# A change to a kernel

A Trainium2 kernel in raw Bass. Each change is traced through the code before it is run; then its result is given, and at the end why.

## The inputs

From the reference program:

~~~python
kernel_name = 'mk_adaln_ffn_d1_seqx_r4_e41378'
_drawn_inputs = setup_inputs
def setup_inputs(seed: int=0):
    np.random.seed(seed)
    _w = jnp.asarray
    def _rec_inputs():
        import jax
        import jax.numpy as jnp
        _rk = jax.random.key(seed)
        x = -7.109e-05 + 0.9999 * jax.random.normal(jax.random.fold_in(_rk, 1), (128, 64, 1024), jnp.float32)
        _lenS = 64 - jax.random.randint(jax.random.fold_in(_rk, 7), (128,), 0, max(1, 64 // 4) + 1, jnp.int32)
        _lenS2 = 64 - jax.random.randint(jax.random.fold_in(_rk, 8), (128,), 0, max(1, 64 // 4) + 1, jnp.int32)
        itok_B_0_15 = jax.random.randint(jax.random.fold_in(_rk, 11), (128,), 0, 16, jnp.int32)
        return (x, itok_B_0_15)
    x, itok_B_0_15 = _rec_inputs()
    def _L0_cond_setup():
        import jax, jax.numpy as jnp
        import numpy as np
        NUM_CONDITIONS = 16
        IN_CH = 64
        OUT_CH = 64
        B = 64
        T = 1024
        key = jax.random.key(seed)
        k_x, k_w, k_c = jax.random.split(key, 3)
        x = jax.random.normal(k_x, (B, IN_CH, T), dtype=jnp.float32)
        bound = float(np.sqrt(6.0 / IN_CH))
        weights = jax.random.uniform(k_w, (NUM_CONDITIONS, IN_CH, OUT_CH), dtype=jnp.float32, minval=-bound, maxval=bound)
        condition = jax.random.randint(k_c, (B,), 0, NUM_CONDITIONS, dtype=jnp.int64)
        return {'x': x, 'weights': weights, 'condition': condition}
    _L0_cond_all = _L0_cond_setup()
    _L0_cond_in = {k: v for k, v in _L0_cond_all.items() if k in ('weights',)}
    del _L0_cond_all
    def _L0_ffn_setup():
        import jax, jax.numpy as jnp
        import numpy as np
        FP8_MAX = 448.0
        EPS = 1e-12
        key = jax.random.key(seed)
        k1, k2 = jax.random.split(key)
        x = jax.random.normal(k1, (4, 512, 1024), dtype=jnp.float32)
        weight = jax.random.normal(k2, (1024, 1024), dtype=jnp.float32) * 0.02
        bias = jnp.zeros((1024,), dtype=jnp.float32)
        return {'x': x, 'weight': weight, 'bias': bias}
    _L0_ffn_all = _L0_ffn_setup()
    _L0_ffn_in = {k: v for k, v in _L0_ffn_all.items() if k in ('weight', 'bias')}
    del _L0_ffn_all
    return {'x': x, 'itok_B_0_15': itok_B_0_15, 'L0_cond_weights': _L0_cond_in['weights'], 'L0_ffn_weight': _L0_ffn_in['weight'], 'L0_ffn_bias': _L0_ffn_in['bias']}
def setup_inputs(seed=0):
    import zlib
    import numpy as np
    out = dict(_drawn_inputs(seed))
    spreads = {'L0_ffn_bias': (0.0, 0.1)}
    factors = {}
    for name, (base, spread) in spreads.items():
        noise = np.random.default_rng([zlib.crc32(name.encode()), seed]).standard_normal(out[name].shape)
        drawn = base * np.exp(spread * noise) if base else spread * noise
        out[name] = jnp.asarray(drawn.astype(out[name].dtype))
    for name, factor in factors.items():
        out[name] = (out[name] * factor).astype(out[name].dtype)
    return out
~~~

## The kernel

This version passes the check below.

~~~python
import concourse.bass as bass
from concourse import mybir
from contextlib import ExitStack
F32 = mybir.dt.float32
F16 = mybir.dt.float16
I16 = mybir.dt.int16
I32 = mybir.dt.int32
ALU = mybir.AluOpType
ACT = mybir.ActivationFunctionType
AX_X = mybir.AxisListType.X
P = 128
BANK = 512
Q_MAX = 448.0
EPS = 1e-12
RING = 8
SELS = 4
SLOTS = 48
TRANSIT = 5
HOLD = 6
LAG = 3
def adaln_ffn_kernel(nc: bass.Bass, x, cond, cond_w, ffn_wt, ffn_b, out):
    B, C, T = x.shape
    D = C
    NCOND = cond_w.shape[1] // D
    _, O = ffn_wt.shape
    PAIRS = B * C // P
    TC = T // P
    HALVES = O // BANK
    TURNS = PAIRS // RING
    GROUPS = PAIRS // SELS
    assert 2 * C == P and NCOND * D == T and T == 2 * BANK and O == HALVES * BANK and TC == 8 and PAIRS == 64
    x_rows = x.rearrange("b c t -> (b c) t")
    out_rows = out.rearrange("b c t -> (b c) t")
    LAST = PAIRS - RING
    IN_PSUM = (PAIRS - 3, PAIRS - 2, PAIRS - 1)
    spilled = [12 + 5 * k // 2 for k in range(16)]
    kept = [p for p in range(LAST) if p not in spilled]
    N_SPILL = len(spilled)
    assert len(kept) == SLOTS - RING
    W_AT = SLOTS - TC
    W_FREE = 42
    W_SCALE_AT = 32
    def w_max_at(c):
        return 12 + 2 * c
    def w_clip_at(c):
        return 38 + c
    def place_first():
        free = [(0, slot, None) for slot in range(RING, W_AT)]
        free += [(W_FREE + c, W_AT + c, PAIRS + c) for c in range(TC)]
        slot_of, before = {}, {}
        for p in range(LAST):
            taken = min((f for f in free if f[0] <= p), key=lambda f: f[:2])
            free.remove(taken)
            slot_of[p], before[p] = taken[1:]
            if p in spilled:
                free.append((p + HOLD, taken[1], p))
        return slot_of, before
    slot_of, before = place_first()
    def y_slot(p):
        return slot_of[p] if p < LAST else p % RING
    N_PSUM = len(IN_PSUM)
    order = list(IN_PSUM) + list(range(LAST, PAIRS - N_PSUM)) + kept + spilled
    FIRST_BACK = PAIRS - N_SPILL
    def after_store(j):
        return 5 * j // 2
    def x_slot2(n):
        if n < N_PSUM:
            return order[n] % RING
        if n >= LAST:
            return x_slot2(n - 16)
        return SLOTS if n == N_PSUM else y_slot2(n - 1)
    def y_slot2(n):
        return x_slot2(after_store(n - FIRST_BACK)) if n >= FIRST_BACK else y_slot(order[n])
    def x_count(p):
        return p // RING + (p % RING > 0)
    LAST_PARTS = [slice(0, BANK), slice(BANK, BANK + BANK // 2), slice(BANK + BANK // 2, O)]
    FIRST_PIECES = [(0, 2), (2, 4), (4, TC)]
    with ExitStack() as ctx:
        def sb(name, shape, dt):
            return ctx.enter_context(nc.sbuf_tensor(name, shape, dt))
        def sem(name):
            return ctx.enter_context(nc.semaphore(name))
        slots = sb("slots", [P, SLOTS + 1, T], F32)
        w_qt = sb("w_qt", [P, TC, O], F16)
        bias = sb("bias", [P, O], F32)
        w_sel = sb("w_sel", [P, SELS, P], F32)
        x_q = sb("x_q", [P, 2, T], I16)
        cond_in = sb("cond_in", [1, B], I32)
        w_max = sb("w_max", [P, TC], F32)
        y_max = sb("y_max", [P, PAIRS + 1], F32)
        part_max = sb("part_max", [P, 2], F32)
        all_max = sb("all_max", [P, 2], F32)
        scale = sb("scale", [P, 2], F32)
        scal = sb("scal", [P, 3], F32)
        y_dram = nc.dram_tensor("y_dram", [N_SPILL * P, T], F32)
        w_all = slots[:, SLOTS, :].rearrange("p (k d) -> p k d", k=NCOND)
        consts = x_q[:, :, :].rearrange("p b t -> p (b t)").bitcast(F32)
        ident = consts[:, 0:P]
        ones = consts[:, P:2 * P]
        cond_raw = consts[0:1, 2 * P:2 * P + B].bitcast(I32)
        diags = [consts[:, (3 + k) * P:(4 + k) * P] for k in range(2)]
        def w_raw(c):
            return slots[:, W_AT + c, :]
        def w_int(c):
            return w_qt[:, c, :].bitcast(I16)
        ps_y = ctx.enter_context(nc.psum_tensor("ps_y", [P, 2, T], F32))
        ps_o = ctx.enter_context(nc.psum_tensor("ps_o", [P, 2, O], F32))
        last_quarter = ps_y[:, 0, 0:BANK // 2]
        max_rows = ps_o[:, 0, 0:P]
        unread = ps_o[:, 0, BANK:]
        def y_at(p):
            return ps_o[:, 1, :] if p == IN_PSUM[0] else ps_y[:, p % 2, :]
        s_cond = sem("cond_ready")
        s_wcond = sem("cond_w_loaded")
        s_wload = [sem(f"w_loaded{c}") for c in range(TC)]
        s_xload = [sem(f"x_loaded{r}") for r in range(RING)]
        s_spill = [sem(f"y_spilled{r}") for r in range(TRANSIT)]
        s_xback = [sem(f"x_loaded_again{r}") for r in range(RING)]
        s_yback = [sem(f"y_back{r}") for r in range(4)]
        s_stored = [sem(f"out_stored{r}") for r in range(RING)]
        s_zero = sem("consts_zeroed")
        s_ones = sem("ones_ready")
        s_const = sem("consts_ready")
        s_sel = sem("w_sel_ready")
        s_bias = sem("bias_loaded")
        s_chain = sem("dve_chain")
        s_diag = sem("max_on_diagonal")
        s_rows = sem("max_in_all_rows")
        s_scal = sem("scales_ready")
        s_wint = sem("w_rounded")
        s_wclip = sem("w_clipped")
        s_round = sem("y_rounded")
        s_biased = sem("x_plus_bias_ready")
        s_xq = sem("x_q_ready")
        s_xhalf = {p: [sem(f"x{p}_loaded{h}") for h in range(2)] for p in (0, PAIRS - 1)}
        s_yfirst = sem("last_y_first_half_done")
        s_rfirst = sem("first_pieces_rounded")
        s_xqfirst = sem("first_pieces_of_x_q_ready")
        s_warm = sem("array_kept_busy")
        s_y = sem("y_done")
        s_yred = sem("y_reduced")
        s_ycopy = sem("y_copied")
        s_main = sem("product_done")
        s_fin = sem("out_ready")
        block = ctx.enter_context(nc.Block())
        @block.sync
        def _(sp):
            def load_x(p):
                if p in s_xhalf:
                    for h in range(2):
                        half_t = slice(h * BANK, (h + 1) * BANK)
                        sp.dma_start(slots[:, p % RING, half_t], x_rows[p * P:(p + 1) * P, half_t]
                                     ).then_inc(s_xhalf[p][h], 16)
                    return
                sp.dma_start(slots[:, p % RING, :], x_rows[p * P:(p + 1) * P, :]).then_inc(s_xload[p % RING], 16)
            def spill(p):
                sp.wait_ge(s_ycopy, 2 + p + 1)
                j = spilled.index(p)
                sp.dma_start(y_dram[j * P:(j + 1) * P, :], slots[:, y_slot(p), :]).then_inc(s_spill[j % TRANSIT], 16)
            sp.dma_start(slots[:, SLOTS, :], cond_w).then_inc(s_wcond, 16)
            for p in range(RING):
                load_x(p)
            for p in range(LAST):
                sp.wait_ge(s_y, RING + p + 1)
                load_x(p + RING)
                if p - 1 in spilled:
                    spill(p - 1)
                if p % 2 == 0 and p // 2 < TC:
                    c = p // 2
                    sp.dma_start(w_raw(c), ffn_wt[c * P:(c + 1) * P, :]).then_inc(s_wload[c], 16)
                if p == LAST - 1:
                    sp.dma_start(bias[:, :], ffn_b.rearrange("(a o) -> a o", a=1).broadcast_to([P, O])
                                 ).then_inc(s_bias, 16)
            def load_again(n):
                if n == N_PSUM:
                    sp.wait_ge(s_sel, PAIRS)
                elif n >= LAST:
                    sp.wait_ge(s_stored[n % RING], 16 * (n // RING - 1))
                else:
                    sp.wait_ge(s_round, n)
                sp.dma_start(slots[:, x_slot2(n), :], x_rows[order[n] * P:(order[n] + 1) * P, :]
                             ).then_inc(s_xback[n % RING], 16)
            def store(n):
                sp.wait_ge(s_fin, 2 + n + 1)
                sp.dma_start(out_rows[order[n] * P:(order[n] + 1) * P, :], slots[:, x_slot2(n), :]
                             ).then_inc(s_stored[n % RING], 16)
            def y_back(j):
                m = after_store(j)
                sp.wait_ge(s_stored[m % RING], 16 * (m // RING + 1))
                sp.dma_start(slots[:, x_slot2(m), :], y_dram[j * P:(j + 1) * P, :]).then_inc(s_yback[j % 4], 16)
            load_again(N_PSUM)
            for n in range(PAIRS - 1):
                if N_PSUM < n + 3 < PAIRS:
                    load_again(n + 3)
                store(n)
                for j in range(N_SPILL):
                    if after_store(j) == n - LAG:
                        y_back(j)
            for k, part in enumerate(LAST_PARTS):
                sp.wait_ge(s_fin, 2 + PAIRS + k)
                sp.dma_start(out_rows[order[PAIRS - 1] * P:(order[PAIRS - 1] + 1) * P, part],
                             slots[:, x_slot2(PAIRS - 1), part]).then_inc(s_stored[RING - 1], 16)
            for r in range(RING):
                sp.wait_ge(s_stored[r], 16 * (TURNS + (r == RING - 1) * (len(LAST_PARTS) - 1)))
        @block.gpsimd
        def _(pool):
            pool.memset(ones, 1.0).then_inc(s_ones, 1)
            pool.memset(w_sel[:, :, :], 0.0).then_inc(s_zero, 1)
            pool.memset(ident, 0.0).then_inc(s_zero, 1)
            pool.wait_ge(s_zero, 2)
            pool.affine_select(out=ident, in_=ident, compare_op=ALU.not_equal, fill=1.0, base=0,
                               pattern=[[-1, P]], channel_multiplier=1).then_inc(s_const, 1)
            def select(group, first=False):
                for q in range(SELS):
                    if q % 2 == 0:
                        _, idx = nc.values_load_multi_w_load_instructions(
                            cond_in[0:1, bass.ds((group * SELS + q) * 2, 4)], engines=[mybir.EngineType.Pool],
                            min_val=0, max_val=NCOND - 1,
                            skip_runtime_bounds_check_because="cond_in is clamped to the table's range")
                    if first and q == 0:
                        pool.wait_ge(s_wcond, 16)
                    pool.wait_ge(s_y, group * SELS + (RING - SELS + q + 1))
                    for h in range(2):
                        last = pool.tensor_copy(w_sel[h * C:(h + 1) * C, q, h * D:(h + 1) * D],
                                                w_all[h * C:(h + 1) * C, bass.ds(idx[2 * (q % 2) + h], 1), :]
                                                .rearrange("p a d -> p (a d)"))
                    last.then_inc(s_sel, 1)
            def round_w(c):
                pool.wait_ge(s_wint, 1 + c)
                pool.tensor_scalar(w_int(c), w_raw(c), scal[:, 0:1], 0.0, ALU.mult, ALU.add).then_inc(s_wint, 1)
            pool.wait_ge(s_const, 1)
            pool.wait_ge(s_cond, 17)
            select(0, first=True)
            with pool.Fori(1, 9) as group:
                select(group)
            pool.sem_inc(s_wint, 1)
            pool.wait_ge(s_scal, 1)
            pool.wait_ge(s_sel, 9 * SELS)
            for c in range(3):
                round_w(c)
            pool.wait_ge(s_wint, 1 + 3)
            select(9)
            pool.wait_ge(s_sel, 10 * SELS)
            for c in range(3, 6):
                round_w(c)
            pool.wait_ge(s_wint, 1 + 6)
            select(10)
            pool.wait_ge(s_sel, 11 * SELS)
            for c in range(6, TC):
                round_w(c)
            pool.wait_ge(s_wint, 1 + TC)
            with pool.Fori(11, GROUPS) as group:
                select(group)
        @block.tensor
        def _(pe):
            pe.sem_inc(s_y, RING)
            pe.sem_inc(s_main, 2)
            def spread_max(col):
                pe.wait_ge(s_ones, 1)
                pe.wait_ge(s_diag, col + 1)
                pe.matmul(max_rows, ones, diags[col], start=True, stop=True).then_inc(s_rows, 1)
            def keep_busy(count):
                for _ in range(count):
                    last = pe.matmul(unread, w_qt[:, 0, 0:P], w_qt[:, 0, BANK:], start=True, stop=True)
                return last
            def y_of(p):
                pe.wait_ge(s_sel, p + 1)
                if p not in IN_PSUM:
                    pe.wait_ge(s_ycopy, p + 1)
                elif p > IN_PSUM[0]:
                    pe.wait_ge(s_ycopy, 2 + IN_PSUM[0])
                if p not in s_xhalf:
                    pe.wait_ge(s_xload[p % RING], 16 * x_count(p))
                for c in range(TC):
                    if p in s_xhalf and c % (TC // 2) == 0:
                        pe.wait_ge(s_xhalf[p][c // (TC // 2)], 16)
                    last = pe.matmul(y_at(p)[:, c * P:(c + 1) * P], slots[:, p % RING, c * P:(c + 1) * P],
                                     w_sel[:, p % SELS, :], start=True, stop=True)
                    if p == PAIRS - 1 and c == TC // 2 - 1:
                        last.then_inc(s_yfirst, 1)
                last.then_inc(s_y, 1)
            pe.wait_ge(s_const, 1)
            pe.wait_ge(s_ones, 1)
            for _ in range(8):
                pe.matmul(unread[:, 0:P], ident, ones, start=True, stop=True)
            for p in range(PAIRS - 1):
                if p == W_SCALE_AT:
                    spread_max(0)
                y_of(p)
            pe.wait_ge(s_wclip, TC)
            y_of(PAIRS - 1)
            keep_busy(5)
            spread_max(1)
            keep_busy(8).then_inc(s_warm, 1)
            def product_half(buf, n, c):
                half_out = slice(n * BANK, (n + 1) * BANK)
                return pe.matmul(ps_o[:, buf, half_out], x_q[:, buf, c * P:(c + 1) * P].bitcast(F16),
                                 w_qt[:, c, half_out], start=(c == 0), stop=(c == TC - 1))
            def product_waits(turn, r):
                pe.wait_ge(s_fin, turn * RING + (r + 1))
                pe.wait_ge(s_xq, turn * RING + (r + 1))
            def product(turn, r):
                product_waits(turn, r)
                for c in range(TC):
                    for n in range(HALVES):
                        last = product_half(r % 2, n, c)
                last.then_inc(s_main, 1)
            pe.wait_ge(s_warm, 1)
            for c in range(TC):
                for k, (first, end) in enumerate(FIRST_PIECES):
                    if c == first and end < TC:
                        pe.wait_ge(s_xqfirst, k + 1)
                    if c == first and end == TC:
                        pe.wait_ge(s_xq, 1)
                for n in range(HALVES):
                    last = product_half(0, n, c)
            last.then_inc(s_main, 1)
            for r in range(1, RING):
                product(0, r)
            with pe.Fori(1, TURNS - 1) as turn:
                for r in range(RING):
                    product(turn, r)
            for r in range(RING - 1):
                product(TURNS - 1, r)
            product_waits(TURNS - 1, RING - 1)
            for c in range(TC):
                last = product_half((RING - 1) % 2, 0, c)
            last.then_inc(s_main, 1)
            for part, bank in zip(LAST_PARTS[1:], (ps_o[:, 1, LAST_PARTS[1]], last_quarter)):
                for c in range(TC):
                    last = pe.matmul(bank, x_q[:, 1, c * P:(c + 1) * P].bitcast(F16),
                                     w_qt[:, c, part], start=(c == 0), stop=(c == TC - 1))
                last.then_inc(s_main, 1)
        @block.scalar
        def _(act):
            act.dma_start(cond_raw, cond.rearrange("(a b) -> a b", a=1)).then_inc(s_cond, 16)
            act.sem_inc(s_ycopy, 2)
            for p in range(IN_PSUM[0]):
                slot = y_slot(p)
                gone = before.get(p)
                if gone in spilled:
                    j = spilled.index(gone)
                    act.wait_ge(s_spill[j % TRANSIT], 16 * (j // TRANSIT + 1))
                    act.wait_ge(s_yred, 2 + gone + 1)
                elif gone is not None:
                    act.wait_ge(s_wint, 1 + gone - PAIRS + 1)
                act.wait_ge(s_y, RING + p + 1)
                act.activation(slots[:, slot, :], ps_y[:, p % 2, :], ACT.Copy).then_inc(s_ycopy, 1)
            def round_y(n, y):
                act.wait_ge(s_main, n + 1)
                act.activation(x_q[:, n % 2, :], y, ACT.Copy, scale=scal[:, 1:2]).then_inc(s_round, 1)
            act.wait_ge(s_scal, 2)
            for n in range(PAIRS):
                if n == 0:
                    for first, end in FIRST_PIECES:
                        piece = slice(first * P, end * P)
                        act.activation(x_q[:, 0, piece], y_at(order[0])[:, piece], ACT.Copy, scale=scal[:, 1:2]
                                       ).then_inc(s_round if end == TC else s_rfirst, 1)
                elif n < N_PSUM:
                    round_y(n, y_at(order[n]))
                else:
                    if n >= FIRST_BACK:
                        j = n - FIRST_BACK
                        act.wait_ge(s_yback[j % 4], 16 * (j // 4 + 1))
                    round_y(n, slots[:, y_slot2(n), :])
        @block.vector
        def _(dve):
            done = [0]
            def link(ins):
                done[0] += 1
                ins.then_inc(s_chain, 1)
                dve.wait_ge(s_chain, done[0])
            def scales(col):
                dve.wait_ge(s_rows, col + 1)
                link(dve.tensor_reduce(all_max[:, col:col + 1], max_rows, axis=AX_X, op=ALU.max))
                link(dve.tensor_scalar(scale[:, col:col + 1], all_max[:, col:col + 1], 1.0 / Q_MAX, EPS,
                                       ALU.mult, ALU.max))
                dve.reciprocal(scal[:, col:col + 1], scale[:, col:col + 1]).then_inc(s_scal, 1)
            dve.sem_inc(s_yred, 2)
            dve.sem_inc(s_fin, 2)
            dve.wait_ge(s_cond, 16)
            dve.tensor_scalar(cond_in[:, :], cond_raw, 0.0, float(NCOND - 1), ALU.max, ALU.min).then_inc(s_cond, 1)
            def reduce_y(p, y):
                dve.tensor_reduce(y_max[:, p:p + 1], y, axis=AX_X, op=ALU.max, apply_absolute_value=True
                                  ).then_inc(s_yred, 1)
            for p in range(IN_PSUM[0]):
                dve.wait_ge(s_ycopy, 2 + p + 1)
                reduce_y(p, slots[:, y_slot(p), :])
                for c in range(TC):
                    if w_max_at(c) == p:
                        dve.wait_ge(s_wload[c], 16)
                        link(dve.tensor_reduce(w_max[:, c:c + 1], w_raw(c), axis=AX_X, op=ALU.max,
                                               apply_absolute_value=True))
                if p == w_max_at(TC):
                    link(dve.tensor_reduce(part_max[:, 0:1], w_max[:, :], axis=AX_X, op=ALU.max))
                    dve.wait_ge(s_const, 1)
                    dve.tensor_scalar(diags[0], ident, part_max[:, 0:1], None, ALU.mult).then_inc(s_diag, 1)
                if p == W_SCALE_AT - 1:
                    scales(0)
                for c in range(TC):
                    if w_clip_at(c) == p:
                        dve.wait_ge(s_wint, 1 + c + 1)
                        dve.tensor_scalar(w_qt[:, c, :], w_int(c), -Q_MAX, Q_MAX, ALU.max, ALU.min
                                          ).then_inc(s_wclip, 1)
            for p in IN_PSUM[:-1]:
                dve.wait_ge(s_y, RING + p + 1)
                reduce_y(p, y_at(p))
            p = IN_PSUM[-1]
            for h in range(2):
                if h == 0:
                    dve.wait_ge(s_yfirst, 1)
                else:
                    dve.wait_ge(s_y, RING + p + 1)
                dve.tensor_reduce(y_max[:, p + h:p + h + 1], y_at(p)[:, h * BANK:(h + 1) * BANK], axis=AX_X,
                                  op=ALU.max, apply_absolute_value=True).then_inc(s_yred, 1)
            dve.wait_ge(s_yred, 2 + PAIRS + 1)
            link(dve.tensor_reduce(part_max[:, 1:2], y_max[:, :], axis=AX_X, op=ALU.max))
            dve.tensor_scalar(diags[1], ident, part_max[:, 1:2], None, ALU.mult).then_inc(s_diag, 1)
            scales(1)
            dve.tensor_tensor(scal[:, 2:3], scale[:, 0:1], scale[:, 1:2], ALU.mult).then_inc(s_scal, 1)
            dve.wait_ge(s_scal, 3)
            def clip(n):
                dve.wait_ge(s_round, n + 1)
                dve.tensor_scalar(x_q[:, n % 2, :].bitcast(F16), x_q[:, n % 2, :], -Q_MAX, Q_MAX, ALU.max, ALU.min
                                  ).then_inc(s_xq, 1)
            def add_bias(n):
                if n >= N_PSUM:
                    dve.wait_ge(s_xback[n % RING], 16 * (n // RING + (n % RING >= N_PSUM)))
                xn = slots[:, x_slot2(n), :]
                dve.tensor_tensor(xn, xn, bias[:, :], ALU.add).then_inc(s_biased, 1)
            def finish(n, part=slice(0, O), more=0, product=None):
                dve.wait_ge(s_main, n + 3 + more)
                dve.wait_ge(s_biased, n + 1)
                xn = slots[:, x_slot2(n), part]
                product = ps_o[:, n % 2, part] if product is None else product
                dve.scalar_tensor_tensor(xn, product, scal[:, 2:3], xn, ALU.mult, ALU.add).then_inc(s_fin, 1)
            for k, (first, end) in enumerate(FIRST_PIECES):
                piece = slice(first * P, end * P)
                if end == TC:
                    dve.wait_ge(s_round, 1)
                else:
                    dve.wait_ge(s_rfirst, k + 1)
                dve.tensor_scalar(x_q[:, 0, piece].bitcast(F16), x_q[:, 0, piece], -Q_MAX, Q_MAX, ALU.max, ALU.min
                                  ).then_inc(s_xq if end == TC else s_xqfirst, 1)
            clip(1)
            dve.wait_ge(s_bias, 16)
            add_bias(0)
            for n in range(PAIRS - 2):
                finish(n)
                clip(n + 2)
                add_bias(n + 1)
            add_bias(PAIRS - 1)
            finish(PAIRS - 2)
            for k, part in enumerate(LAST_PARTS):
                finish(PAIRS - 1, part, k, last_quarter if k == 2 else None)
def kernel(x, itok_B_0_15, L0_cond_weights, L0_ffn_weight, L0_ffn_bias):
    import numpy as np
    import concourse.bacc as bacc
    from concourse.bass_utils import run_bass_kernel_spmd
    by_c = np.asarray(L0_cond_weights).transpose(1, 0, 2).reshape(L0_cond_weights.shape[1], -1)
    inputs = {"x": x, "cond": itok_B_0_15, "cond_w": np.concatenate([by_c, by_c]),
              "ffn_wt": np.asarray(L0_ffn_weight).T, "ffn_b": L0_ffn_bias}
    nc = bacc.Bacc("TRN2", target_bir_lowering=False, num_devices=1, dynamic_dma_scratch_size=512)
    arrays, args = {}, []
    for name, a in inputs.items():
        a = np.ascontiguousarray(a)
        arrays[f"in_{name}"] = a
        args.append(nc.dram_tensor(f"in_{name}", a.shape, mybir.dt.from_np(a.dtype), kind="ExternalInput").ap())
    out = nc.dram_tensor("out", arrays["in_x"].shape, F32, kind="ExternalOutput").ap()
    adaln_ffn_kernel(nc, *args, out)
    result = run_bass_kernel_spmd(nc, [arrays], core_ids=[0])
    return result.results[0]["out"]
~~~

## The check

Each version is built for the chip and then run in the instruction-level simulator with its race detector on. The run must end, and the outputs must be finite and agree with the reference within bounds. A version can fail by a data race, a semaphore race, a deadlock, NaN or inf, wrong values, a read of memory that it has not written, or a refusal by the build. The simulator fills memory that was never written with NaN and refuses most reads of bytes that still belong to an earlier tile.

## Change 1, to the kernel above

~~~diff
--- before.py
+++ after.py
@@ -18,7 +18,7 @@
 TRANSIT = 5
 HOLD = 6
 LAG = 3
-def adaln_ffn_kernel(nc: bass.Bass, x, cond, cond_w, ffn_wt, ffn_b, out):
+def adaln_ffn_kernel(nc: bass.Bass, x, x_half, cond, cond_w, ffn_wt, ffn_b, out):
     B, C, T = x.shape
     D = C
     NCOND = cond_w.shape[1] // D
@@ -27,13 +27,13 @@
     TC = T // P
     HALVES = O // BANK
     TURNS = PAIRS // RING
-    GROUPS = PAIRS // SELS
     assert 2 * C == P and NCOND * D == T and T == 2 * BANK and O == HALVES * BANK and TC == 8 and PAIRS == 64
     x_rows = x.rearrange("b c t -> (b c) t")
     out_rows = out.rearrange("b c t -> (b c) t")
     LAST = PAIRS - RING
     IN_PSUM = (PAIRS - 3, PAIRS - 2, PAIRS - 1)
     spilled = [12 + 5 * k // 2 for k in range(16)]
+    rows_first = spilled[2:14:2]
     kept = [p for p in range(LAST) if p not in spilled]
     N_SPILL = len(spilled)
     assert len(kept) == SLOTS - RING
@@ -61,16 +61,21 @@
     N_PSUM = len(IN_PSUM)
     order = list(IN_PSUM) + list(range(LAST, PAIRS - N_PSUM)) + kept + spilled
     FIRST_BACK = PAIRS - N_SPILL
+    row_steps = [FIRST_BACK + spilled.index(p) for p in rows_first]
+    EARLY = 4
     def after_store(j):
         return 5 * j // 2
     def x_slot2(n):
         if n < N_PSUM:
             return order[n] % RING
-        if n >= LAST:
+        if n >= LAST + 4:
             return x_slot2(n - 16)
         return SLOTS if n == N_PSUM else y_slot2(n - 1)
     def y_slot2(n):
         return x_slot2(after_store(n - FIRST_BACK)) if n >= FIRST_BACK else y_slot(order[n])
+    def turn_slot(n):
+        m = 38 + row_steps.index(n)
+        return x_slot2(m), m
     def x_count(p):
         return p // RING + (p % RING > 0)
     LAST_PARTS = [slice(0, BANK), slice(BANK, BANK + BANK // 2), slice(BANK + BANK // 2, O)]
@@ -98,11 +103,16 @@
         ident = consts[:, 0:P]
         ones = consts[:, P:2 * P]
         cond_raw = consts[0:1, 2 * P:2 * P + B].bitcast(I32)
+        w_pair = consts[:, 5 * P:7 * P].rearrange("p (k d) -> p k d", k=2)
         diags = [consts[:, (3 + k) * P:(4 + k) * P] for k in range(2)]
         def w_raw(c):
             return slots[:, W_AT + c, :]
         def w_int(c):
             return w_qt[:, c, :].bitcast(I16)
+        def by_rows(n):
+            return slots[:, turn_slot(n)[0], 0:T // 2].bitcast(I16)
+        def turned(n):
+            return slots[:, turn_slot(n)[0], T // 2:T].bitcast(F16)
         ps_y = ctx.enter_context(nc.psum_tensor("ps_y", [P, 2, T], F32))
         ps_o = ctx.enter_context(nc.psum_tensor("ps_o", [P, 2, O], F32))
         last_quarter = ps_y[:, 0, 0:BANK // 2]
@@ -136,6 +146,9 @@
         s_yfirst = sem("last_y_first_half_done")
         s_rfirst = sem("first_pieces_rounded")
         s_xqfirst = sem("first_pieces_of_x_q_ready")
+        s_rowround = sem("rows_rounded")
+        s_rowclip = sem("rows_clipped")
+        s_turned = [sem(f"rows_turned{k}") for k in range(len(row_steps))]
         s_warm = sem("array_kept_busy")
         s_y = sem("y_done")
         s_yred = sem("y_reduced")
@@ -152,7 +165,8 @@
                         sp.dma_start(slots[:, p % RING, half_t], x_rows[p * P:(p + 1) * P, half_t]
                                      ).then_inc(s_xhalf[p][h], 16)
                     return
-                sp.dma_start(slots[:, p % RING, :], x_rows[p * P:(p + 1) * P, :]).then_inc(s_xload[p % RING], 16)
+                rows = x_half[p] if p in rows_first else x_rows[p * P:(p + 1) * P, :]
+                sp.dma_start(slots[:, p % RING, :], rows).then_inc(s_xload[p % RING], 16)
             def spill(p):
                 sp.wait_ge(s_ycopy, 2 + p + 1)
                 j = spilled.index(p)
@@ -174,7 +188,7 @@
             def load_again(n):
                 if n == N_PSUM:
                     sp.wait_ge(s_sel, PAIRS)
-                elif n >= LAST:
+                elif n >= LAST + 4:
                     sp.wait_ge(s_stored[n % RING], 16 * (n // RING - 1))
                 else:
                     sp.wait_ge(s_round, n)
@@ -210,47 +224,52 @@
             pool.wait_ge(s_zero, 2)
             pool.affine_select(out=ident, in_=ident, compare_op=ALU.not_equal, fill=1.0, base=0,
                                pattern=[[-1, P]], channel_multiplier=1).then_inc(s_const, 1)
-            def select(group, first=False):
-                for q in range(SELS):
-                    if q % 2 == 0:
-                        _, idx = nc.values_load_multi_w_load_instructions(
-                            cond_in[0:1, bass.ds((group * SELS + q) * 2, 4)], engines=[mybir.EngineType.Pool],
-                            min_val=0, max_val=NCOND - 1,
-                            skip_runtime_bounds_check_because="cond_in is clamped to the table's range")
-                    if first and q == 0:
+            def conditions(p):
+                return nc.values_load_multi_w_load_instructions(
+                    cond_in[0:1, 2 * p:2 * p + 4], engines=[mybir.EngineType.Pool], min_val=0, max_val=NCOND - 1,
+                    skip_runtime_bounds_check_because="cond_in is clamped to the table's range")[1]
+            def select(first, end):
+                for p in range(first, end):
+                    if p % 2 == 0:
+                        idx = conditions(p)
+                    if p == 0:
                         pool.wait_ge(s_wcond, 16)
-                    pool.wait_ge(s_y, group * SELS + (RING - SELS + q + 1))
+                    pool.wait_ge(s_y, RING - SELS + p + 1)
                     for h in range(2):
-                        last = pool.tensor_copy(w_sel[h * C:(h + 1) * C, q, h * D:(h + 1) * D],
-                                                w_all[h * C:(h + 1) * C, bass.ds(idx[2 * (q % 2) + h], 1), :]
-                                                .rearrange("p a d -> p (a d)"))
+                        w = w_all[:, bass.ds(idx[2 * (p % 2) + h], 1), :].rearrange("p a d -> p (a d)")
+                        if p in rows_first:
+                            k = rows_first.index(p)
+                            if k >= 2 and h == 0:
+                                pool.wait_ge(s_y, RING + rows_first[k - 2] + 1)
+                            for rows in (slice(0, C), slice(C, P)):
+                                last = pool.tensor_copy(w_pair[rows, k % 2, h * D:(h + 1) * D], w[rows])
+                        else:
+                            rows = slice(h * C, (h + 1) * C)
+                            last = pool.tensor_copy(w_sel[rows, p % SELS, h * D:(h + 1) * D], w[rows])
                     last.then_inc(s_sel, 1)
             def round_w(c):
                 pool.wait_ge(s_wint, 1 + c)
                 pool.tensor_scalar(w_int(c), w_raw(c), scal[:, 0:1], 0.0, ALU.mult, ALU.add).then_inc(s_wint, 1)
             pool.wait_ge(s_const, 1)
             pool.wait_ge(s_cond, 17)
-            select(0, first=True)
-            with pool.Fori(1, 9) as group:
-                select(group)
+            select(0, 9 * SELS)
             pool.sem_inc(s_wint, 1)
             pool.wait_ge(s_scal, 1)
             pool.wait_ge(s_sel, 9 * SELS)
             for c in range(3):
                 round_w(c)
             pool.wait_ge(s_wint, 1 + 3)
-            select(9)
+            select(9 * SELS, 10 * SELS)
             pool.wait_ge(s_sel, 10 * SELS)
             for c in range(3, 6):
                 round_w(c)
             pool.wait_ge(s_wint, 1 + 6)
-            select(10)
+            select(10 * SELS, 11 * SELS)
             pool.wait_ge(s_sel, 11 * SELS)
             for c in range(6, TC):
                 round_w(c)
             pool.wait_ge(s_wint, 1 + TC)
-            with pool.Fori(11, GROUPS) as group:
-                select(group)
+            select(11 * SELS, PAIRS)
         @block.tensor
         def _(pe):
             pe.sem_inc(s_y, RING)
@@ -271,6 +290,16 @@
                     pe.wait_ge(s_ycopy, 2 + IN_PSUM[0])
                 if p not in s_xhalf:
                     pe.wait_ge(s_xload[p % RING], 16 * x_count(p))
+                if p in rows_first:
+                    for g in range(2):
+                        for h in range(2):
+                            rows, cols = slice(g * C, (g + 1) * C), slice(h * D, (h + 1) * D)
+                            last = pe.matmul(y_at(p)[cols, g * BANK:(g + 1) * BANK],
+                                             w_pair[rows, rows_first.index(p) % 2, cols],
+                                             slots[rows, p % RING, h * BANK:(h + 1) * BANK], start=True, stop=True,
+                                             tile_position=(g * C, h * D))
+                    last.then_inc(s_y, 1)
+                    return
                 for c in range(TC):
                     if p in s_xhalf and c % (TC // 2) == 0:
                         pe.wait_ge(s_xhalf[p][c // (TC // 2)], 16)
@@ -317,11 +346,21 @@
             last.then_inc(s_main, 1)
             for r in range(1, RING):
                 product(0, r)
-            with pe.Fori(1, TURNS - 1) as turn:
+            with pe.Fori(1, FIRST_BACK // RING) as turn:
                 for r in range(RING):
                     product(turn, r)
-            for r in range(RING - 1):
-                product(TURNS - 1, r)
+            for n in range(FIRST_BACK, PAIRS - 1):
+                if n not in row_steps:
+                    product(n // RING, n % RING)
+                    continue
+                product_waits(n // RING, n % RING)
+                pe.wait_ge(s_turned[row_steps.index(n)], 16)
+                for c in range(TC):
+                    for h in range(HALVES):
+                        half_out = slice(h * BANK, (h + 1) * BANK)
+                        last = pe.matmul(ps_o[:, n % 2, half_out], turned(n)[:, c * P:(c + 1) * P],
+                                         w_qt[:, c, half_out], start=(c == 0), stop=(c == TC - 1))
+                last.then_inc(s_main, 1)
             product_waits(TURNS - 1, RING - 1)
             for c in range(TC):
                 last = product_half((RING - 1) % 2, 0, c)
@@ -349,6 +388,9 @@
             def round_y(n, y):
                 act.wait_ge(s_main, n + 1)
                 act.activation(x_q[:, n % 2, :], y, ACT.Copy, scale=scal[:, 1:2]).then_inc(s_round, 1)
+            def back_wait(n):
+                j = n - FIRST_BACK
+                act.wait_ge(s_yback[j % 4], 16 * (j // 4 + 1))
             act.wait_ge(s_scal, 2)
             for n in range(PAIRS):
                 if n == 0:
@@ -358,11 +400,24 @@
                                        ).then_inc(s_round if end == TC else s_rfirst, 1)
                 elif n < N_PSUM:
                     round_y(n, y_at(order[n]))
+                elif n in row_steps:
+                    act.sem_inc(s_round, 1)
                 else:
                     if n >= FIRST_BACK:
-                        j = n - FIRST_BACK
-                        act.wait_ge(s_yback[j % 4], 16 * (j // 4 + 1))
+                        back_wait(n)
                     round_y(n, slots[:, y_slot2(n), :])
+                if n + EARLY in row_steps:
+                    later = n + EARLY
+                    back_wait(later)
+                    m = turn_slot(later)[1]
+                    act.wait_ge(s_stored[m % RING], 16 * (m // RING + 1))
+                    act.activation(by_rows(later), slots[:, y_slot2(later), :], ACT.Copy, scale=scal[:, 1:2]
+                                   ).then_inc(s_rowround, 1)
+                if n + EARLY - 1 in row_steps:
+                    k = row_steps.index(n + EARLY - 1)
+                    act.wait_ge(s_rowclip, k + 1)
+                    act.dma_start_transpose(turned(row_steps[k]).rearrange("p (c q) -> p c q", c=TC),
+                                            by_rows(row_steps[k]).bitcast(F16)).then_inc(s_turned[k], 16)
         @block.vector
         def _(dve):
             done = [0]
@@ -447,7 +502,15 @@
             add_bias(0)
             for n in range(PAIRS - 2):
                 finish(n)
-                clip(n + 2)
+                if n + 2 in row_steps:
+                    dve.sem_inc(s_xq, 1)
+                else:
+                    clip(n + 2)
+                if n + 2 + EARLY in row_steps:
+                    later = n + 2 + EARLY
+                    dve.wait_ge(s_rowround, row_steps.index(later) + 1)
+                    dve.tensor_scalar(by_rows(later).bitcast(F16), by_rows(later), -Q_MAX, Q_MAX, ALU.max, ALU.min
+                                      ).then_inc(s_rowclip, 1)
                 add_bias(n + 1)
             add_bias(PAIRS - 1)
             finish(PAIRS - 2)
@@ -458,7 +521,9 @@
     import concourse.bacc as bacc
     from concourse.bass_utils import run_bass_kernel_spmd
     by_c = np.asarray(L0_cond_weights).transpose(1, 0, 2).reshape(L0_cond_weights.shape[1], -1)
-    inputs = {"x": x, "cond": itok_B_0_15, "cond_w": np.concatenate([by_c, by_c]),
+    pairs = np.asarray(x).reshape(-1, 2, x.shape[1], 2, x.shape[2] // 2)
+    x_half = pairs.transpose(0, 3, 2, 1, 4).reshape(len(pairs), 2 * x.shape[1], x.shape[2])
+    inputs = {"x": x, "x_half": x_half, "cond": itok_B_0_15, "cond_w": np.concatenate([by_c, by_c]),
               "ffn_wt": np.asarray(L0_ffn_weight).T, "ffn_b": L0_ffn_bias}
     nc = bacc.Bacc("TRN2", target_bir_lowering=False, num_devices=1, dynamic_dma_scratch_size=512)
     arrays, args = {}, []
~~~

### Trace

1. The diff in order.
- Signature and constants: adds `x_half`, drops `GROUPS`, adds `rows_first`, `row_steps` and `EARLY = 4`. `x_slot2` and `load_again` switch at `LAST + 4` instead of `LAST`. `turn_slot` is new.
- Buffers: `w_pair` inside `x_q`; `by_rows` and `turned` inside `slots`; eight new semaphores.
- sync: `load_x` takes `x_half[p]` for some pairs.
- gpsimd: `select` is unrolled and fills `w_pair` for those pairs.
- tensor: four tiled matmuls for those pairs; the product of the row steps reads `turned(n)`.
- scalar: early rounding, a DMA transpose, and `sem_inc` on `s_round`.
- vector: row clip, and `sem_inc` on `s_xq`.
- host: builds `x_half`.

2. Indices. `spilled` is 12,14,17,19,22,24,27,29,32,34,37,39,42,44,47,49. `rows_first` is 17,22,27,32,37,42, at j = 2,4,6,8,10,12. `row_steps` is 50,52,54,56,58,60, and `turn_slot` uses m = 38..43. All these p are below 61 and none is in `s_xhalf`, so the load wait `s_xload` applies.

3. Are the m = 38..43 slots free? `after_store(j)` gives 0,2,5,...,35,37, so no y comes back into them. `x_slot2(60..63)` now reuses m = 44..47. Steps 56..59, which formerly reused 40..43, take `y_slot2(n - 1)`, the slot whose y has just been rounded. Step 56 takes the slot of m = 17 and step 59 that of m = 25. Each slot has one owner at a time.

4. `consts` holds 2*1024*2/4 = 1024 floats, or 8P. ident, ones, cond_raw and diags fill 0..5P, and `w_pair` is 5P..7P. It lies in `x_q` buffer 1, first rewritten by `round_y(1)` after `s_scal` 2, long after the last read in y_of(42). It does not overlap the diagonals.

5. Is `w_pair` fully written? For each h, both row halves get `w[rows]` at columns h*D. The whole 128 x 128 block is written, and `w_all` carries the table twice. Reusing buffer k % 2 waits for `RING + rows_first[k - 2] + 1`: pair 27 waits for y of 17. PE needs no later selection to reach y of 17, so there is no cycle. `s_sel` rises once per pair as before. Odd pairs use `idx` loaded at the even pair, entries 2 and 3. The last load is `cond_in[0:1, 124:128]`, inside 128.

6. Values. `x_half[p]` has row g*64+c and column h*512+t for batch h, time half g. The matmul of `w_pair[rows g, cols h]` (K=64, M=64) with N=512 gives y at partition h*64+d, column g*512+t: rows (b,d) by time. The usual y has time on partitions. Maximum and spill do not depend on layout, and the turn comes later.

7. PSUM: row tile g writes bank g of `ps_y[:, p % 2]`, so different row tiles never share a bank. The Trainium skill's PSUM page forbids two row tiles in one bank at once; column tiles on disjoint partitions may share. Start partitions 0 and 64 agree with `tile_position`. Each output uses `start=True, stop=True` with disjoint quadrants per bank, so clearing the bits harms nothing. The wait on `s_ycopy` p+1 frees the buffer.

8. Transpose: `by_rows` is 1024 two-byte values in the first 2048 bytes of the slot, `turned` the other 2048. Input [128,1024], output `p (c q)` with c=8, q=128: output partition is time within chunk c, q the row. That matches `turned(n)[:, c * P:(c + 1) * P]` against `w_qt[:, c, ...]`. Two-byte dtype, SBUF destination, ACT issue. All transposes come from ACT, a single stream, so the corruption between streams does not arise.

9. Chain for step 50: at ACT n=46 the waits are `s_yback[2]` 16 and `s_stored[6]` 80 (store 38), then `s_rowround`. DVE at n=44 waits `s_rowround` 1 and clips. ACT at n=47 waits `s_rowclip` 1, and PE waits `s_turned[0]` 16. Does DVE n=44 block ACT 46? `round_y(46)` needs `s_main` 47, product 44, already done before finish(44). Store 38 is far behind. No cycle. Middle: step 54 pairs ACT 50 with DVE 48. Last: step 60 pairs ACT 56 with DVE 54, m=43, transpose at ACT 57. ACT 56 is itself a row step and waits for no product there.

10. Can `s_stored` be met by another store? For m=40, the wait `s_stored[0]` 96 may coincide with store 48, since finish(48) comes before DVE's wait for rowround 3. The printed old code also has load_again(56) waiting for 96 after store 48 was issued. That alone does not close it. In time store 40 is some eight steps earlier, so bytes are very likely landed; whether the detector counts queue order is not visible. It stays a small risk.

11. `act.sem_inc(s_round, 1)` at n=50: is it after activation 49? ACT issues `round_y(49)`, passes `s_rowclip` 2, issues the transpose for 52, then increments. DVE's clip(49) waits for `s_round` 50, which is also reachable by 49 completions plus this one. The PSUM page warns that a sequencer-only increment does not signal completion of engine work before it. load_again(56) with `s_round` 56 has the same shape. If the builder's `sem_inc` runs ahead of the activation, this is a race; if it keeps the engine's order, the count is exact. The printed lines do not show which.

12. `dve.sem_inc(s_xq, 1)` for step 50 follows finish(48), which waits for `s_biased` 49. add_bias(48) was issued after clip(49) on a FIFO engine. So the increment comes after clip(49) has completed, and PE's wait is sound.

13. Round of 51 writes `x_q` buffer 1 after `s_main` 52, product 49. load_again(51) overwrites the y of step 50 with `s_round` 51, while that y was read at ACT 46, ahead of the later rounds. PE's `Fori(1, 6)` covers steps 8..47, the unrolled part 48..62, the tail 63. About 78 semaphores are in use, below the 256 on the core, of which some are reserved.

14. Weighing: data layout, slot ownership, banks and chains close. The riskiest new access is the activation into `by_rows`, closed by `act.wait_ge(s_stored[m % RING], 16 * (m // RING + 1))`. The remaining doubt is the bare `sem_inc` on `s_round`, which would show as a race. The forecast leans narrowly to a pass.

Verdict before the run: it passes the check (chance of passing: 60 in 100).

### Result

The version failed with a semaphore race.

~~~text
SemaphoreRace: Activation (I-3750) increments semaphore 154:y_rounded from 50 to 51 and is not ordered after SP (I-437)'s wait for it >= 50, which can be met by Activation (I-3747) (incremented it to 50) and also by this update: on hardware the wait may pass after either.
~~~

## Trying a fix

Step 11 named this doubt. `act.sem_inc(s_round, 1)` at n = 50 makes 51 without following the completion of `round_y(49)`, which makes 50, so SP's wait in `load_again(50)` may count either. The repair orders the bare increment after count n, at every row step.

~~~diff
--- before.py
+++ after.py
@@ -402,4 +402,5 @@
                     round_y(n, y_at(order[n]))
                 elif n in row_steps:
+                    act.wait_ge(s_round, n)
                     act.sem_inc(s_round, 1)
                 else:
~~~

At steps 50, 52, ..., 60 the new wait needs exactly the n increments issued earlier on ACT, so it cannot deadlock and orders the bare one after them. It also covers the early reads of y that `load_again(n + 1)` relies on. The bare `s_xq` increment already follows `clip` through the wait on `s_biased`. What remains is a fault in later untested steps: the `s_stored` waits beside later stores, or the transposed product. Chance of passing: 77 in 100.

The patched version passed the check.

The run confirms that the wait before each bare increment of `s_round` removes the race; the patched version was not run on a chip. It is a cure and keeps the whole change. ACT holds its later work until activation n - 1 completes. The forecast's "`load_again(n + 1)` relies on" fails at n = 60: `load_again(61)` waits for `s_stored`.

## Why change 1 failed

The rule that decides: an increment that a wait did not count must be ordered after that wait or after the increments that it counted; `act.sem_inc(s_round, 1)` was ordered after neither. The Trainium skill's PSUM page supplies the mechanism: a sequencer-only instruction waits for earlier work to be dispatched, not completed. Before the change only activations raised `s_round`, and ScalarE completes those in order. On a chip the early count could corrupt data.

The trace in hindsight. Step 11 had the mechanism, including `clip(49)` reaching 50 through the bare increment, yet wrote "The printed lines do not show which", and step 14 leaned to a pass. The PSUM page, which step 11 cited, already denies completion order, and no printed wait made ACT wait for activation 49. The step named `load_again(56)`, which has the same shape, but not the earlier `load_again(50)`. Step 13 looked at `load_again(51)` only.

Step 14's "chains close" did not hold while that doubt stood. Step 12 is sound: on DVE, `finish(48)` waits for `s_biased` 49, so `clip(49)` is complete before the bare `s_xq` increment.

The patched version leaves step 10's waits as they were. ACT's wait for `s_stored[0]` at 96 can coincide with store 48 in flight. Step 10 named only m = 40; the waits for m = 41, 42 and 43 stand in the same way beside stores 49, 50 and 51.

To carry over. When a skipped engine step is replaced by a bare `sem_inc` to keep a count in line, find every wait for a lower value, first those for the value just below, and check that the bare increment is ordered after the preceding engine instruction's completion, or after that wait. If only dispatch order separates the two increments and the bare one is not ordered after the wait, the count does not prove the work done.
